# A change to a kernel

A Trainium2 kernel in raw Bass. Each change is traced through the code before it is run; then its result is given, and at the end why.

## The inputs

The reference program's inputs, by name, type and shape:

~~~text
L0_attn_x: float32 [1, 4096, 256]
L0_attn_Wq: float32 [256, 256]
L0_attn_bq: float32 [256]
L0_attn_Wk: float32 [256, 256]
L0_attn_bk: float32 [256]
L0_attn_Wv: float32 [256, 256]
L0_attn_bv: float32 [256]
L0_attn_Wo: float32 [256, 256]
L0_attn_bo: float32 [256]
L0_attn_dp_w1: float32 [256, 128]
L0_attn_dp_b1: float32 [128]
L0_attn_ln_g: float32 [128]
L0_attn_ln_b: float32 [128]
L0_attn_dp_w2: float32 [128, 1]
L0_attn_dp_b2: float32 [1]
L0_attn_g_w1: float32 [1, 16]
L0_attn_g_b1: float32 [16]
L0_attn_g_w2: float32 [16, 1]
L0_attn_g_b2: float32 [1]
L0_ffn_w_shared_in: float32 [256, 512]
L0_ffn_w_shared_out: float32 [256, 256]
L0_ffn_w1_shared: float32 [256, 512]
L0_ffn_w2: float32 [8, 256, 256]
L0_ffn_w_gate: float32 [256, 8]
L0_ffn_gate_bias: float32 [8]
L0_c: float32 [1, 256]
L0_wmod: float32 [256, 1536]
L1_attn_Wq: float32 [256, 256]
L1_attn_Wk: float32 [256, 256]
L1_attn_Wv: float32 [256, 256]
L1_attn_Wb: float32 [256, 4]
L1_attn_Wgamma: float32 [256, 4]
L1_attn_rot_logit: float32 [4]
L1_attn_conv_q: float32 [256, 4]
L1_attn_conv_k: float32 [256, 4]
L1_attn_conv_v: float32 [256, 4]
L1_attn_o_norm_w: float32 [64]
L1_attn_Wo: float32 [256, 256]
L1_attn_frac_conv_w: float32 [4, 256, 2]
L1_attn_frac_gate_w: float32 [256, 1]
L1_attn_frac_gate_b: float32 [1]
L1_attn_mixer_norm_w: float32 [256]
L1_ffn_weight_q: int8 [256, 256]
L1_ffn_weight_scale: float32 [256]
L1_ffn_bias: float32 [256]
L1_c: float32 [1, 256]
L1_wmod: float32 [256, 1536]
~~~

## The kernel

This version passes the check below. Parts that the changes do not touch are left out, as marked.

~~~python
import concourse.bass as bass
from concourse import mybir
from contextlib import ExitStack
F32 = mybir.dt.float32
BF16 = mybir.dt.bfloat16
ACT = mybir.ActivationFunctionType
ALU = mybir.AluOpType
AX = mybir.AxisListType
P = 128
S, E = 4096, 256
T = S // P
G = S // 512
J = 4
EH = E // P
H, DH = 16, 16
HID = 128
# ... lines 17 to 19 left out
class Steps:
    def __init__(self, *names, back=1):
        self.primed = back * len(names)
        self.at = {n: i + 1 for i, n in enumerate(names)}
        self.n = len(names)
    def __call__(self, turn, name):
        return turn * self.n + self.primed + self.at[name]
def bcast(ap, n):
    return ap.rearrange("(o c) -> o c", o=1).broadcast_to([n, ap.shape[0]])
def project_weights(w2):
    flat = w2[:].rearrange("p h e n -> p (h e n)")
    wqk = flat[:, 0:EH * 2 * E].rearrange("p (h i n) -> p h i n", h=EH, i=2)
    wvh = flat[:, EH * 2 * E:EH * (3 * E + HID)].rearrange("p (h n) -> p h n", h=EH)
    end = EH * (3 * E + HID)
    return wqk, wvh, flat[:, end:end + 4], flat[0:1, end + 4:end + 4 + E + HID]
def setup(nc, k, d, sb, sem, x_res, first_weights, xl, wl):
    ld = sem("loaded_weights")
    n_ld = [0]
    def load(q, dst, src):
        q.dma_start(dst, src, allow_slow_non_contiguous=True).then_inc(ld, 16)
        n_ld[0] += 16
# ... lines 41 to 50 left out
    k["ones"] = sb("ones", [P, P], F32)
    with ExitStack() as st:
# ... lines 53 to 61 left out
        a_copied, v_copied, v_done = sem("rows_copied_act"), sem("rows_copied_dve"), sem("mod_done")
        block = st.enter_context(nc.Block())
        @block.sync
        def _(sp):
# ... lines 66 to 69 left out
            wqk, wvh, bqk, bvh = first_weights
# ... lines 71 to 108 left out
                    last = nc.vector.tensor_scalar(k[f"silubc{l}"][:, h, :], k["ones"][:],
                                                   k[f"silu{l}"][:, h:h + 1], None, ALU.mult)
# ... lines 111 to 142 left out
        def _(pe):
# ... lines 144 to 153 left out
            for l, n, at in ((0, 0, 0), (0, 1, 6), (1, 2, 0)):
                for m in range(4):
# ... lines 156 to 168 stand in the diff
            return st.enter_context(nc.sbuf_tensor(f"project_{n}", s, t))
        def ps(n, s, t=F32):
            return st.enter_context(nc.psum_tensor(f"project_{n}", s, t))
        wqk, wvh, bqk, bvh = first_weights
# ... lines 173 to 185 stand in the diff
        block = st.enter_context(nc.Block())
# ... lines 187 to 213 stand in the diff
            act.wait_ge(wl, 16 * 8)
            act.wait_ge(pd, 4)
            def spread(g):
                act.wait_ge(fvd, FV(g, "aggr"))
                nc.scalar.activation(sd[:], mv[:, :, 1], ACT.Sqrt, bias=eps[:]).then_inc(fad, 1)
# ... lines 219 to 261 stand in the diff
                dve.wait_ge(fvd, FV(g, "stats"))
                dve.wait_ge(fad, FA(g - 1, "std"))
                dve.sem_inc(held, 1)
# ... lines 265 to 270 stand in the diff
                dve.wait_ge(fmd, FM(g - 1, "tp"))
                for j in range(J):
                    last = nc.vector.tensor_scalar(xn[:, j, :], xt[:, j, :], mv[:, j, 0:1], rs[:, j:j + 1],
                                                   ALU.subtract, ALU.mult)
# ... lines 275 to 350 stand in the diff
    def __init__(self, sb, sem, qk_dram):
        self.KX, self.QX = sb("head_KX", [P, S], BF16), sb("head_QX", [P, S], BF16)
        self.loaded, self.qk_dram = sem("first_head_loaded"), qk_dram
        self.mask, self.mask_in = sb("head_mask", [P, 2, P]), sem("mask_in")
        self.of_part = [KPARTS.count(p) + QPARTS.count(p) for p in range(3)]
    def load_group(self, sp, p, part, cols, landed):
        for r in range(6):
            if KPARTS[r] == p:
                sp.dma_start(self.KX[DH * r:DH * r + DH, cols], part[0:DH, 2, :]).then_inc(landed, 16)
            if QPARTS[r] == p:
                sp.dma_start(self.QX[DH * r:DH * r + DH, cols], part[0:DH, 0, :]).then_inc(landed, 16)
    def load(self, sp, h, KX, QX, landed):
        for r in range(6):
            sp.dma_start(KX[DH * r:DH * r + DH, :], self.qk_dram[KPARTS[r]][bass.ds(E + h * DH, DH), :])\
                .then_inc(landed, 16)
            sp.dma_start(QX[DH * r:DH * r + DH, :], self.qk_dram[QPARTS[r]][bass.ds(h * DH, DH), :])\
                .then_inc(landed, 16)
class Gate:
    def __init__(self, nc, d, sb, sem, v17, HD):
        self.nc, self.d, self.v17, self.HD = nc, d, v17, HD
        self.rows = sb("gate_rows", [P, 3, HID])
        self.grow = sb("gate_grow", [P, 3, GW])
        self.g2 = sb("gate_g2", [P, 2])
# ... lines 374 to 379 stand in the diff
            sp.dma_start(self.rows[:, i, :], bcast(d[f"L0_attn_{n}"], P)).then_inc(wl, 16)
        sp.dma_start(self.rows[:, 2, :], bcast(d["L0_attn_dp_w2"].rearrange("a o -> (a o)"), P)).then_inc(wl, 16)
        sp.dma_start(self.grow[:, 0, :], bcast(d["L0_attn_g_w1"].rearrange("o a -> (o a)"), P)).then_inc(wl, 16)
        sp.dma_start(self.grow[:, 1, :], bcast(d["L0_attn_g_b1"], P)).then_inc(wl, 16)
# ... lines 384 to 397 stand in the diff
        def sum_over(a, width, done):
            while width > 1:
                width //= 2
                nc.gpsimd.tensor_tensor(a[:, :, 0:width], a[:, :, 0:width], a[:, :, width:2 * width],
                                        ALU.add).then_inc(pd, 1)
                done += 1
                pool.wait_ge(pd, done)
        pool.wait_ge(self.wl, 16 * 8)
        nc.gpsimd.tensor_tensor(HD[:], HD[:], row(0), ALU.mult).then_inc(pd, 1)
        pool.wait_ge(pd, 1)
        nc.gpsimd.tensor_tensor(HD[:], HD[:], row(1), ALU.add).then_inc(pd, 1)
        pool.wait_ge(self.ad, 1)
        nc.gpsimd.tensor_tensor(HD[:], HD[:], row(2), ALU.mult).then_inc(pd, 1)
        pool.wait_ge(pd, 3)
        sum_over(HD, HID, 3)
        nc.gpsimd.tensor_scalar(HD[:, :, 0:1], HD[:, :, 0:1], self.g2[:, 0:1], None, ALU.add).then_inc(pd, 1)
        pool.wait_ge(pd, 11)
        nc.gpsimd.tensor_tensor(G1[:], HD[:, :, 0:1].broadcast_to([P, T, GW]), wide(0), ALU.mult).then_inc(pd, 1)
        pool.wait_ge(pd, 12)
        nc.gpsimd.tensor_tensor(G1[:], G1[:], wide(1), ALU.add).then_inc(pd, 1)
        pool.wait_ge(self.ad, 2)
        nc.gpsimd.tensor_tensor(G1[:], G1[:], wide(2), ALU.mult).then_inc(pd, 1)
# ... lines 420 to 431 stand in the diff
    NPT = 4
    CH = S // 512
# ... lines 434 to 461 left out
    NB = 3
    TURNS = 4
    with ExitStack() as st:
        def sb(n, s, t=F32):
            return st.enter_context(nc.sbuf_tensor(f"attn_{n}", s, t))
# ... lines 467 to 475 stand in the diff
        nmT = sb("nmT", [32, P]); rT = sb("rT", [32, P])
        parts = sb("parts", [32, 3, P], BF16)
        ES = [ps(f"ES{b}", [P, BLK]) for b in range(2)]
        MS = [ps(f"MS{b}", [P, 512]) for b in range(3)]
        OP = ps("OP", [P, 512])
        held = sem("pool_held")
        mask_in, ready = head.mask_in, sem("attn_ready")
        loaded = [head.loaded] + [sem(f"qk_loaded{b}") for b in range(1, NB)]
        max_set = sem("max_set")
        max_scores, max_taken, negmax = sem("max_scores"), sem("max_taken"), sem("negmax")
        split, v_copied, max_rows = sem("max_split"), sem("v_copied"), sem("max_rows")
# ... lines 487 to 492 stand in the diff
            def load(h, b):
                head.load(sp, h, KX[b], QX[b], loaded[b])
            def store(h, s, j, c, landed):
                sp.dma_start(ot_dram[bass.ds(h * (DH + 1), DH + 1), 512 * c:512 * c + 512],
                             OS[s][32 * j:32 * j + DH + 1, :]).then_inc(landed, 16)
            def turn(h, b, more):
                for j in reversed(range(TILES)):
# ... lines 500 to 502 left out
                    if isinstance(h, int) and h == H - 1 and j == TILES - 1:
                        sp.wait_ge(first_out[j], 16 * H + 16)
                        first_loads(sp)
# ... lines 506 to 509 left out
                if more:
                    sp.wait_ge(exp_scores, HALVES * h + HALVES)
                    sp.sem_inc(sheld, 1)
                    load(h + NB, b)
# ... lines 514 to 521 stand in the diff
                for b in range(NB):
                    turn(NB * i + b, b, True)
            for h in range(NB * TURNS, H):
                turn(h, h % NB, h + NB < H)
            for j in range(TILES):
# ... lines 527 to 533 stand in the diff
                nc.gpsimd.tensor_copy(VH[b][:].rearrange("p t (o c) -> p t o c", o=1),
                                      v17[:, :, bass.ds(h, 1), :]).then_inc(v_copied, 1)
                pool.wait_ge(max_taken, taken)
                pool.sem_inc(held, 1)
                nc.gpsimd.tensor_scalar(parts[:, 0, :], nmT[:], 1.0, None, ALU.mult).then_inc(split, 1)
                pool.wait_ge(split, 4 * h + 5)
                nc.gpsimd.tensor_tensor(rT[:], nmT[:], parts[:, 0, :], ALU.subtract).then_inc(split, 1)
                pool.wait_ge(split, 4 * h + 6)
                pool.sem_inc(held, 1)
                nc.gpsimd.tensor_scalar(parts[:, 1, :], rT[:], 1.0, None, ALU.mult).then_inc(split, 1)
                pool.wait_ge(split, 4 * h + 7)
                nc.gpsimd.tensor_tensor(parts[:, 2, :], rT[:], parts[:, 1, :], ALU.subtract).then_inc(split, 1)
                pool.wait_ge(split, 4 * h + 8)
                pool.sem_inc(held, 1)
# ... lines 548 to 559 stand in the diff
            def take_first(h, j, n):
                act.wait_ge(pv_done, STEPS * h + n + 1 + 3 * STEPS)
                act.wait_ge(first_out[j], 16 * h + 16)
                nc.scalar.activation(OS[0][32 * j:32 * j + 32, :], OP[32 * j:32 * j + 32, :],
                                     ACT.Copy).then_inc(o_evac, 1)
            def take_last(h):
                act.wait_ge(pv_done, STEPS * h + 3 * STEPS)
                act.wait_ge(last_out, 64 * h + 64)
# ... lines 568 to 575 stand in the diff
                        take_last(h)
                    if n >= 2 and n - 2 in FIRST_END:
                        take_first(h, FIRST_END[n - 2], n - 2)
                    for half in range(2):
# ... lines 580 to 583 left out
                        nc.scalar.activation(PT[u % NPT][:, 512 - wa:512 + wb], ES[half][:, 512 - wa:512 + wb],
                                             ACT.Exp, scale=DH ** -0.5).then_inc(exp_done, 1)
# ... lines 586 to 621 left out
        def _(pe):
            def max_piece(b, slot, n):
# ... lines 624 to 630 left out
                for g in range(4):
                    r = slice(32 * g, 32 * g + 32)
                    seen = w - 96 + 32 * g if diag else w
                    last = nc.tensor.matmul(MS[slot][r, 0:seen], QX[b][0:ROWS, i * P + 32 * g:i * P + 32 * g + 32],
# ... lines 635 to 640 stand in the diff
            def entry(h, b, r, e):
                slot = (r + e) % 3
# ... lines 643 to 646 left out
                    max_piece(b, slot, e - (e > TURN_AT))
# ... lines 648 to 653 stand in the diff
                    o = o if o == 512 else 512 - w
                    a = 512 * c + 512 - w
                    diag = kt >= 4 * c
                    if diag:
                        for g in range(4):
                            r = slice(32 * g, 32 * g + 32)
                            nc.tensor.matmul(ES[half][r, o:o + 32 * g + 32], k["identb"][:, r],
# ... lines 661 to 682 left out
            def turn(h, i, b, one, two):
                for n in range(STEPS):
# ... lines 685 to 696 left out
                    for half in range(2):
                        if n + 1 < STEPS:
                            scores(h, b, n + 1, half)
                        elif one:
                            scores(h + 1, (b + 1) % NB, 0, half)
# ... lines 702 to 708 left out
            for n in range(NP):
# ... lines 710 to 716 stand in the diff
            for half in range(2):
                scores(0, 0, 0, half)
            for h in range(H):
                turn(h, h // NB, h % NB, h + 1 < H, h + 2 < H)
NEXP = 8
FIRST = G // 2
class FirstGroup:
    def __init__(self, sem, buffer, ot_dram):
        both = buffer[:].rearrange("p (a h n) -> p a h n", a=2, h=EH)
        self.OTg, self.LB = both[:, 0, :, :], both[:, 1, :, :]
        self.ot3 = ot_dram.rearrange("(h r) q -> h r q", r=DH + 1)
        self.ol, self.first_rec, self.divided = sem("attn_loaded"), sem("first_reciprocals"), sem("first_divided")
    def load(self, sp, q, factors):
        cols = bass.ds(q * 512, 512)
        for h in range(EH):
            hs = slice(8 * h, 8 * h + 8)
            sp.dma_start(self.OTg[:, h, :], self.ot3[hs, 0:DH, cols]).then_inc(self.ol, 16)
            sp.dma_start(self.LB[:, h, :], factors[hs, :, cols].broadcast_to([8, DH, 512])).then_inc(self.ol, 16)
    def load_first(self, sp):
# ... lines 736 to 741 left out
def layer0_weights(nc, k, d, sb, sem, x_res, w2):
# ... lines 743 to 746 left out
    wl, scaled = sem("w3_loaded"), sem("w3_scaled")
# ... lines 748 to 771 left out
def layer0_out(nc, k, d, sem, x_res, inv_dram, weights, later_loads, first_group, last_out):
    FV = Steps("att", "x1", "stats", "aggr", "rstd", "xn", back=0)
    FA = Steps("std", "hT", back=0)
    FM = Steps("wo", "tp", back=0)
    V = Steps("lbias", "lmax", "lsub", "esum", "erec", "p", "gt", "eq", "eqm", "cnt", "rank", "w", "s_0", "s_1", "s_2", "s_3",
              *[f"acc_{j}_{e}" for j in range(J) for e in range(NEXP + 1)])
    A = Steps("exp", "sg_0", "sg_1", "sg_2", "sg_3")
    M = Steps("lg", "ab_0", "ab_1", "ab_2", "ab_3",
              *[n for j in range(J) for n in (f"sh_{j}", *[f"ex_{j}_{e}" for e in range(NEXP // 2)])])
    with ExitStack() as st:
        def sb(n, s, t=F32):
            return st.enter_context(nc.sbuf_tensor(f"l0out_{n}", s, t))
        def ps(n, s, t=F32):
            return st.enter_context(nc.psum_tensor(f"l0out_{n}", s, t))
# ... lines 786 to 789 left out
        eps = sb("eps", [P, 1])
# ... lines 791 to 795 left out
        tp = ps("tp", [P, EH, 512]); ring = ps("ring", [P, 4, 512]); shp = ps("shp", [P, 512]); lgp = ps("lgp", [P, 512])
        eps_set = sem("eps_set")
        sums = sem("sums")
        vd, ad, md, held = sem("p3_dve"), sem("p3_act"), sem("p3_pe"), sem("p3_held")
        fvd, fad, fmd = sem("p3_front_dve"), sem("p3_front_act"), sem("p3_front_pe")
# ... lines 801 to 803 left out
        def _(sp):
# ... lines 805 to 812 left out
            def load(g, q):
                sp.wait_ge(fmd, FM(g - 1, "wo"))
                sp.sem_inc(sheld, 1)
                first_group.load(sp, q, inv_rows)
# ... lines 817 to 824 left out
        def _(act):
            act.wait_ge(eps_set, 1)
            def front(g):
# ... lines 828 to 830 left out
                for h in range(EH):
                    last = nc.scalar.activation(hT[:, h, :], tp[:, h, :], ACT.Identity,
                                                bias=k["mod0"][:, 6 + h:7 + h], scale=k["mod0"][:, 8 + h:9 + h])
# ... lines 834 to 851 left out
        def _(dve):
# ... lines 853 to 858 left out
            def residual(g, q):
                xt = x_res[:, bass.ds(q * J, J), :]
# ... lines 861 to 875 left out
            def normalise(g, q):
                xt = x_res[:, bass.ds(q * J, J), :]
                dve.wait_ge(fad, FA(g, "std"))
                nc.vector.reciprocal(rs[:], sd[:]).then_inc(fvd, 1)
                dve.wait_ge(fvd, FV(g, "rstd"))
                for j in range(J):
                    last = nc.vector.tensor_scalar(xn[:, j, :], xt[:, j, :], mv[:, j, 0:1], rs[:, j:j + 1],
                                                   ALU.subtract, ALU.mult)
                last.then_inc(fvd, 1)
# ... lines 885 to 917 left out
            def experts(g, j, q):
                xt = x_res[:, bass.ds(q * J, J), :]
# ... lines 920 to 957 left out
        def _(pe):
            pe.wait_ge(scaled, 2)
            def project(g, first=False):
                if not first:
                    pe.wait_ge(fad, FA(g - 1, "hT"))
                pe.wait_ge(fvd, FV(g, "att"))
                for j in range(J):
                    dst = tp[:, j // 2, (j % 2) * E:(j % 2) * E + E]
                    for h in range(EH):
                        last = nc.tensor.matmul(dst, OTg[:, h, j * P:(j + 1) * P], wo[:, h, :],
                                                start=(h == 0), stop=(h == 1))
                last.then_inc(fmd, 1)
            def turn_over(g):
                pe.wait_ge(fvd, FV(g, "xn"))
                for h in range(EH):
                    for j in range(J):
                        last = nc.tensor.transpose(tp[:, h, j * P:(j + 1) * P], xn[:, j, h * P:(h + 1) * P],
                                                   k["ident"][:])
                last.then_inc(fmd, 1)
            def network(g):
                pe.wait_ge(fad, FA(g, "hT"))
                pe.wait_ge(vd, V(g - 1, f"acc_{J - 1}_0"))
                for j in range(J):
                    dst = lgp[:, j * NEXP:(j + 1) * NEXP]
# ... lines 982 to 1033 left out
def layer1_weights(nc, d, sb, sem):
# ... lines 1035 to 1037 left out
    wl = sem("w4_loaded")
# ... lines 1039 to 1065 left out
    BM = Steps(*[f"nat_{j}" for j in range(J)], *[f"qkT_{j}" for j in range(J)], "G")
# ... lines 1067 to 1069 left out
        def sb(n, s, t=F32):
            return st.enter_context(nc.sbuf_tensor(f"front_{n}", s, t))
        def ps(n, s, t=F32):
            return st.enter_context(nc.psum_tensor(f"front_{n}", s, t))
        wq, wl9, b9, cw, fw, mw, mix, trim, wl = weights
        f1 = sb("f1", [P, EH]); omx = sb("omx", [P, HB])
        st6 = sb("st6", [P, J, 6]); mv = sb("mv", [P, J, 2]); sd = sb("sd", [P, J]); rs = sb("rs", [P, J])
        eps = sb("eps", [P, 2])
# ... lines 1078 to 1090 left out
        tp = ps("tp", [P, 512]); mx = ps("mx", [P, 2, 512]); pr = ps("pr", [P, 2, 512]); nat = ps("nat", [P, 512])
# ... lines 1092 to 1097 left out
        held, sheld, pheld = sem("p4_held"), sem("p4_sp_held"), sem("p4_pool_held")
# ... lines 1099 to 1109 left out
            def load(g):
                for i, table in enumerate((cos_v, sin_v)):
                    for j in range(J):
                        sp.dma_start(cs[:, i, j, :, :], table[:, bass.ds(g * J + j, 1), :].broadcast_to([P, HB, 32]))\
                            .then_inc(csl, 16)
# ... lines 1115 to 1167 left out
            def spread(g):
                act.wait_ge(zvd, ZV(g, "aggr"))
                nc.scalar.activation(sd[:], mv[:, :, 1], ACT.Sqrt, bias=eps[:, 0:1]).then_inc(zad, 1)
            def modulate(g, b):
                for h in range(EH):
                    act.wait_ge(zmd, ZM(g, f"tp_{h}"))
                    if h == 0:
                        act.wait_ge(amd, AM(g - 2, "ftp"))
                    nc.scalar.activation(hT[b][:, h, 0:8], hT[1 - b][:, h, 512:520], ACT.Copy)
                    nc.scalar.activation(hT[b][:, h, 8:], tp[:], ACT.Identity,
                                         bias=k["mod1"][:, h:h + 1], scale=k["mod1"][:, 2 + h:3 + h]).then_inc(zad, 1)
# ... lines 1179 to 1313 left out
            def normalise(g):
                xt = x_res[:, bass.ds(g * J, J), :]
                dve.wait_ge(zad, ZA(g, "std"))
                nc.vector.reciprocal(rs[:], sd[:]).then_inc(zvd, 1)
                dve.wait_ge(zvd, ZV(g, "rstd"))
                for j in range(J):
                    last = nc.vector.tensor_scalar(xn[:, j, :], xt[:, j, :], mv[:, j, 0:1], rs[:, j:j + 1],
                                                   ALU.subtract, ALU.mult)
                last.then_inc(zvd, 1)
# ... lines 1323 to 1347 left out
            def take_values(g, j):
                if j == 0:
                    dve.wait_ge(bod, BO(g, "bt"))
                    dve.wait_ge(xout[1], 16 * g + 16)
                dve.wait_ge(bmd, BM(g, f"nat_{j}"))
                nc.vector.tensor_tensor(vk[:, j, :, 0:DK], vals[:, j % 2, :].rearrange("p (h c) -> p h c", h=HB),
                                        bt4[:, j, :].rearrange("p (h o) -> p h o", o=1)
                                        .broadcast_to([P, HB, DK]), ALU.mult).then_inc(bvd, 1)
# ... lines 1356 to 1466 left out
            def turn_over(g, heads):
                if heads:
                    pe.wait_ge(bad, BA(g - 2, "X_3"))
                for h in range(EH):
                    pe.wait_ge(zvd, ZV(g, "xn"))
                    pe.wait_ge(zad, ZA(g, "hT_0") if h else ZA(g - 1, "hT_1"))
                    for j in range(J):
                        last = nc.tensor.transpose(tp[:, j * P:(j + 1) * P], xn[:, j, h * P:(h + 1) * P], k["ident"][:])
                    last.then_inc(zmd, 1)
# ... lines 1476 to 1591 left out
def recurrence(nc, k, d, sem, x_res, gam, AF, o_all, kn_dram, vk_dram, qk_dram, tt_dram, out):
# ... lines 1593 to 1601 left out
    U = 2
# ... lines 1603 to 1608 left out
    before = [sum(len(column_blocks(r)) for r in range(1, i)) for i in range(C + 1)]
    with ExitStack() as st:
        def sb(n, s, t=F32):
            return st.enter_context(nc.sbuf_tensor(f"delta_{n}", s, t))
        def ps(n, s, t=F32):
            return st.enter_context(nc.psum_tensor(f"delta_{n}", s, t))
# ... lines 1615 to 1641 left out
        on = sb("on", [P, U, E]); oT = sb("oT", [P, EH, U * P])
# ... lines 1643 to 1647 left out
        wl, gm_done, gm_mm, gm_cp = sem("w5_loaded"), sem("gm_done"), sem("gm_mm"), sem("gm_copied")
# ... lines 1649 to 1655 left out
        held, sheld, aheld, theld = (sem(f"p5_{n}_held") for n in ("pool", "sp", "act", "pe"))
# ... lines 1657 to 1782 left out
            def spread(n):
                act.wait_ge(v2, V2(n, "aggr"))
                nc.scalar.activation(sd[:], mv[:, :, 1], ACT.Sqrt, bias=eps[:]).then_inc(a2, 1)
# ... lines 1786 to 2034 left out
        def _(pe):
            pe.wait_ge(gm_done, 2)
            for par in range(2):
                last = nc.tensor.matmul(rp[DK * par:DK * par + DK, 0:T * CT * 2], k["ones"][:, 0:DK],
                                        GM[:, :, par, :, :], start=True, stop=True)
# ... lines 2040 to 2130 left out
            def project(n, j):
                if j == 0:
                    pe.wait_ge(a1, A1(n, "oT"))
                for h in range(EH):
                    last = nc.tensor.matmul(rows[:, j, :], oT[:, h, j * P:(j + 1) * P], wo[:, h, :],
                                            start=(h == 0), stop=(h == 1))
                if j == U - 1:
                    last.then_inc(m1, 1)
# ... lines 2139 to 2221 left out
def build(nc, d, out):
    qk_parts = nc.dram_tensor("qk_parts", [3, 2 * E, S], BF16, kind="Internal").ap()
    ot = nc.dram_tensor("attn_out", [H * (DH + 1), S], F32, kind="Internal").ap()
# ... lines 2225 to 2230 left out
    with ExitStack() as st:
        def sb(n, s, t):
            return st.enter_context(nc.sbuf_tensor(n, s, t))
        def sem(n):
            return st.enter_context(nc.semaphore(n))
        k = {}
        x_res = sb("x_res", [P, T, E], F32)
# ... lines 2238 to 2240 left out
        xl, wl = sem("x_loaded"), sem("w1_loaded")
        first_weights = project_weights(w2)
        setup(nc, k, d, sb, sem, x_res, first_weights, xl, wl)
        with ExitStack() as first:
            def early(n, s, t):
                return first.enter_context(nc.sbuf_tensor(n, s, t))
            weights0, issue0, scale0 = layer0_weights(nc, k, d, early, sem, x_res, w2)
            after_attention = early("after_attention", [P, S // 2], F32)
            last_rows = early("last_rows", [P, 512], F32)
            last_out = sem("last_out")
            first_group = FirstGroup(sem, after_attention, ot)
            def after_max(dve):
                scale0(dve)
                first_group.divide_first(nc, dve)
            with ExitStack() as attn:
                def wide(n, s, t=F32):
                    return attn.enter_context(nc.sbuf_tensor(n, s, t))
                v17 = wide("v17", [P, T, H, DH + 1])
                HD = wide("drift_hidden", [P, T, HID])
# ... lines 2260 to 2268 stand in the diff
        o_all = sb("o_all", [P, T, E], F32)
        recurrence(nc, k, d, sem, x_res, gam, AF, o_all, kn, vk, qk, tt, out)
def constants():
# ... lines 2272 to 2275 left out
    ang = np.arange(S, dtype=np.float32)[:, None] * inv.astype(np.float32)[None, :]
    same = i[:, None] // C == i[None, :] // C
# ... lines 2278 to 2306 left out
~~~

## The check

Each version is built for the chip and then run in the instruction-level simulator with its race detector on. The run must end, and the outputs must be finite and agree with the reference within bounds. A version can fail by a data race, a semaphore race, a deadlock, NaN or inf, wrong values, a read of memory that it has not written, or a refusal by the build. The simulator fills memory that was never written with NaN and refuses most reads of bytes that still belong to an earlier tile.

## Change 1, to the kernel above

~~~diff
--- before.py
+++ after.py
@@ -156,13 +156,15 @@
                     last = nc.tensor.matmul(colp[:, 12 * l + at + m:12 * l + at + m + 1],
                                             line[:, n, m * P:(m + 1) * P], k["ones"][0:1, 0:1], start=True, stop=True)
             last.then_inc(cols_done, 1)
-def project(nc, k, d, sem, x_res, v17, HD, qk_dram, first_weights, xl, wl, gate, head):
+def project(nc, k, d, sem, x_res, HD, qk_dram, first_weights, xl, wl, gate, head, hT):
     FV = Steps("stats", "aggr", "rstd", "xn")
     FA = Steps("std", "hT")
     FM = Steps("tp")
-    V = Steps("r1_0", "r1_1", "r1_2", "r1_3", "v", "haggr", "hrstd", "hn")
-    A = Steps("hi_0", "mid_0", "hi_1", "mid_1", "hi_2", "mid_2", "hi_3", "mid_3", "hstd")
-    M = Steps("qk_0", "qk_1", "qk_2", "qk_3", "vh_0", "vh_1", "vh_2", "vh_3")
+    V = Steps("r1_0", "r1_1", "r1_2", "r1_3")
+    HV = Steps("hstats", "haggr", "hrstd", "hn", back=2)
+    A = Steps("hi_0", "hi_1", "mid_0", "hi_2", "mid_1", "hi_3", "mid_2", "mid_3")
+    HA = Steps("hstd")
+    M = Steps("qk_0", "qk_1", "qk_2", "qk_3", "drift")
     HI, MID, LO = (16 + 16 * n for n in head.of_part)
     with ExitStack() as st:
         def sb(n, s, t=F32):
@@ -173,13 +175,17 @@
         st6 = sb("st6", [P, J, 6]); mv = sb("mv", [P, J, 2]); sd = sb("sd", [P, J]); rs = sb("rs", [P, J])
         hs6 = sb("hs6", [P, J, 6]); hmv = sb("hmv", [P, J, 2]); hsd = sb("hsd", [P, J]); hrs = sb("hrs", [P, J])
         xn = sb("xn", [P, J, E])
-        hT = sb("hT", [P, EH, 512])
-        hi = sb("hi", [P, 4, 512], BF16); mid = sb("mid", [P, 4, 512], BF16); lo = sb("lo", [P, 4, 512], BF16)
-        r1 = sb("r1", [P, 4, 512])
+        hi = [sb(f"hi{b}", [P, 4, 512], BF16) for b in range(2)]
+        mid = [sb(f"mid{b}", [P, 4, 512], BF16) for b in range(2)]
+        lo = sb("lo", [P, 4, 512], BF16)
+        r1 = sb("r1", [P, 2, 512])
         eps = sb("eps", [P, 1])
-        tp = ps("tp", [P, EH, 512]); qkp = ps("qkp", [P, 2, 512]); vhp = ps("vhp", [P, 4, 512])
+        tp = ps("tp", [P, EH, 512]); qkp = ps("qkp", [P, 4, 512]); hp = ps("hp", [P, 2, J, HID])
         vd, ad, md, pd = sem("p1_dve"), sem("p1_act"), sem("p1_pe"), sem("p1_pool")
-        hi_out, mid_out, lo_out = sem("hi_out"), sem("mid_out"), sem("lo_out")
+        hvd, had = sem("p1_drift_dve"), sem("p1_drift_act")
+        hi_out = [sem(f"hi_out{b}") for b in range(2)]
+        mid_out = [sem(f"mid_out{b}") for b in range(2)]
+        lo_out = sem("lo_out")
         fvd, fad, fmd = sem("p1_front_dve"), sem("p1_front_act"), sem("p1_front_pe")
         held = sem("aggr_held")
         sheld = sem("project_sp_held")
@@ -187,27 +193,27 @@
         qk_out = [part.rearrange("(m p) n -> p m n", p=P) for part in qk_dram]
         @block.sync
         def _(sp):
-            for out in (hi_out, mid_out, lo_out):
-                sp.sem_inc(out, 16)
             sp.dma_start(head.mask[:], d["c_mask"].rearrange("a p n -> p a n")).then_inc(head.mask_in, 16)
             gate.load(sp)
-            with sp.Fori(0, G) as g:
+            for g in range(G):
+                b = g % 2
                 cols = bass.ds(g * 512, 512)
                 sp.wait_ge(ad, A(g, "hi_3"))
                 sp.sem_inc(sheld, 1)
-                sp.dma_start(qk_out[0][:, :, cols], hi[:]).then_inc(hi_out, 16)
-                head.load_group(sp, 0, hi, cols, hi_out)
+                sp.dma_start(qk_out[0][:, :, cols], hi[b][:]).then_inc(hi_out[b], 16)
+                head.load_group(sp, 0, hi[b], cols, hi_out[b])
                 sp.wait_ge(ad, A(g, "mid_3"))
                 sp.sem_inc(sheld, 1)
-                sp.dma_start(qk_out[1][:, :, cols], mid[:]).then_inc(mid_out, 16)
-                head.load_group(sp, 1, mid, cols, mid_out)
+                sp.dma_start(qk_out[1][:, :, cols], mid[b][:]).then_inc(mid_out[b], 16)
+                head.load_group(sp, 1, mid[b], cols, mid_out[b])
                 sp.wait_ge(pd, 4 * g + 8)
                 sp.sem_inc(sheld, 1)
                 sp.dma_start(qk_out[2][:, :, cols], lo[:]).then_inc(lo_out, 16)
                 head.load_group(sp, 2, lo, cols, lo_out)
-            sp.wait_ge(hi_out, HI * G + 16)
-            sp.wait_ge(mid_out, MID * G + 16)
-            sp.wait_ge(lo_out, LO * G + 16)
+            for b in range(2):
+                sp.wait_ge(hi_out[b], HI * (G // 2))
+                sp.wait_ge(mid_out[b], MID * (G // 2))
+            sp.wait_ge(lo_out, LO * G)
             sp.sem_inc(head.loaded, 12 * 16)
         @block.scalar
         def _(act):
@@ -219,43 +225,60 @@
             def modulate(g):
                 act.wait_ge(fmd, FM(g, "tp"))
                 for h in range(EH):
-                    last = nc.scalar.activation(hT[:, h, :], tp[:, h, :], ACT.Identity,
+                    last = nc.scalar.activation(hT[g][:, h, :], tp[:, h, :], ACT.Identity,
                                                 bias=k["mod0"][:, h:h + 1], scale=k["mod0"][:, 2 + h:3 + h])
                 last.then_inc(fad, 1)
-            def parts(g, more):
-                for m in range(4):
-                    if m == 2 and more:
-                        spread(g + 1)
-                    act.wait_ge(md, M(g, f"qk_{m}"))
-                    act.wait_ge(hi_out, HI * g + 16)
-                    nc.scalar.activation(hi[:, m, :], qkp[:, m % 2, :], ACT.Identity, bias=bqk[:, m:m + 1])\
-                        .then_inc(ad, 1)
-                    act.wait_ge(vd, V(g, f"r1_{m}"))
-                    act.wait_ge(mid_out, MID * g + 16)
-                    nc.scalar.activation(mid[:, m, :], r1[:, m, :], ACT.Copy).then_inc(ad, 1)
-                act.wait_ge(vd, V(g, "haggr"))
-                nc.scalar.activation(hsd[:], hmv[:, :, 1], ACT.Sqrt, bias=eps[:]).then_inc(ad, 1)
+            def first_part(g, m):
+                act.wait_ge(md, M(g, f"qk_{m}"))
+                if g >= 2:
+                    act.wait_ge(hi_out[g % 2], HI * (g // 2))
+                nc.scalar.activation(hi[g % 2][:, m, :], qkp[:, m, :], ACT.Identity, bias=bqk[:, m:m + 1])\
+                    .then_inc(ad, 1)
+            def second_part(g, m):
+                act.wait_ge(vd, V(g, f"r1_{m}"))
+                if g >= 2:
+                    act.wait_ge(mid_out[g % 2], MID * (g // 2))
+                nc.scalar.activation(mid[g % 2][:, m, :], r1[:, m % 2, :], ACT.Copy).then_inc(ad, 1)
+            def drift_spread(g):
+                act.wait_ge(hvd, HV(g, "haggr"))
+                nc.scalar.activation(hsd[:], hmv[:, :, 1], ACT.Sqrt, bias=eps[:]).then_inc(had, 1)
             act.sem_inc(ad, A.primed)
             act.sem_inc(fad, FA.primed)
+            act.sem_inc(had, HA.primed)
             spread(0)
             modulate(0)
-            for g in range(0, G - 1):
-                parts(g, True)
-                modulate(g + 1)
-            parts(G - 1, False)
+            spread(1)
+            for g in range(G):
+                first_part(g, 0)
+                if g + 1 < G:
+                    modulate(g + 1)
+                first_part(g, 1)
+                second_part(g, 0)
+                if g + 2 < G:
+                    spread(g + 2)
+                first_part(g, 2)
+                second_part(g, 1)
+                first_part(g, 3)
+                if g >= 1:
+                    drift_spread(g - 1)
+                second_part(g, 2)
+                second_part(g, 3)
+            drift_spread(G - 1)
         @block.gpsimd
         def _(pool):
             nc.gpsimd.memset(eps[:], LN_EPS)
-            nc.gpsimd.memset(v17[:, :, :, DH:DH + 1], 1.0).then_inc(pd, 4)
-            with pool.Fori(0, G) as g:
+            nc.gpsimd.memset(gate.v17[:, :, :, DH:DH + 1], 1.0).then_inc(pd, 4)
+            for g in range(G):
                 for m in range(4):
                     pool.wait_ge(ad, A(g, f"mid_{m}"))
-                    pool.wait_ge(lo_out, LO * g + 16)
-                    nc.gpsimd.tensor_tensor(lo[:, m, :], r1[:, m, :], mid[:, m, :], ALU.subtract).then_inc(pd, 1)
+                    if g >= 1:
+                        pool.wait_ge(lo_out, LO * g)
+                    nc.gpsimd.tensor_tensor(lo[:, m, :], r1[:, m % 2, :], mid[g % 2][:, m, :],
+                                            ALU.subtract).then_inc(pd, 1)
         @block.vector
         def _(dve):
-            def normalise(g):
-                xt = x_res[:, bass.ds(g * J, J), :]
+            def statistics(g):
+                xt = x_res[:, J * g:J * g + J, :]
                 for j in range(J):
                     last = nc.vector.bn_stats(st6[:, j, :], xt[:, j, :])
                 last.then_inc(fvd, 1)
@@ -265,6 +288,8 @@
                 for j in range(J):
                     last = nc.vector.bn_aggr(mv[:, j, :], st6[:, j, :])
                 last.then_inc(fvd, 1)
+            def normalise(g):
+                xt = x_res[:, J * g:J * g + J, :]
                 dve.wait_ge(fad, FA(g, "std"))
                 nc.vector.reciprocal(rs[:], sd[:]).then_inc(fvd, 1)
                 dve.wait_ge(fvd, FV(g, "rstd"))
@@ -275,76 +300,87 @@
                 last.then_inc(fvd, 1)
             def rest(g, m):
                 dve.wait_ge(ad, A(g, f"hi_{m}"))
-                dve.wait_ge(pd, 4 * g + m + 1)
-                nc.vector.scalar_tensor_tensor(r1[:, m, :], qkp[:, m % 2, :], bqk[:, m:m + 1], hi[:, m, :],
+                dve.wait_ge(pd, 4 * g + m + 3)
+                nc.vector.scalar_tensor_tensor(r1[:, m % 2, :], qkp[:, m, :], bqk[:, m:m + 1], hi[g % 2][:, m, :],
                                                ALU.add, ALU.subtract).then_inc(vd, 1)
-            def values(g):
+            def drift_statistics(g):
+                dve.wait_ge(md, M(g, "drift"))
                 for j in range(J):
-                    dve.wait_ge(md, M(g, f"vh_{j}"))
-                    nc.vector.tensor_copy(v17[:, bass.ds(g * J + j, 1), :, 0:DH],
-                                          vhp[:, j, 0:E].rearrange("p (o h c) -> p o h c", o=1, c=DH))
-                    last = nc.vector.bn_stats(hs6[:, j, :], vhp[:, j, E:E + HID])
-                last.then_inc(vd, 1)
-                dve.wait_ge(vd, V(g, "v"))
+                    last = nc.vector.bn_stats(hs6[:, j, :], hp[:, g % 2, j, :])
+                last.then_inc(hvd, 1)
+                dve.wait_ge(hvd, HV(g, "hstats"))
                 dve.sem_inc(held, 1)
                 for j in range(J):
                     last = nc.vector.bn_aggr(hmv[:, j, :], hs6[:, j, :])
-                last.then_inc(vd, 1)
-                dve.wait_ge(ad, A(g, "hstd"))
-                nc.vector.reciprocal(hrs[:], hsd[:]).then_inc(vd, 1)
-                dve.wait_ge(vd, V(g, "hrstd"))
+                last.then_inc(hvd, 1)
+            def drift_normalise(g):
+                dve.wait_ge(had, HA(g, "hstd"))
+                nc.vector.reciprocal(hrs[:], hsd[:]).then_inc(hvd, 1)
+                dve.wait_ge(hvd, HV(g, "hrstd"))
                 for j in range(J):
-                    last = nc.vector.tensor_scalar(HD[:, bass.ds(g * J + j, 1), :],
-                                                   vhp[:, j, E:E + HID].rearrange("p (o c) -> p o c", o=1),
+                    last = nc.vector.tensor_scalar(HD[:, J * g + j, :], hp[:, g % 2, j, :],
                                                    hmv[:, j, 0:1], hrs[:, j:j + 1], ALU.subtract, ALU.mult)
-                last.then_inc(vd, 1)
+                last.then_inc(hvd, 1)
             dve.wait_ge(xl, 16 * G)
             dve.sem_inc(fvd, FV.primed)
             dve.sem_inc(vd, V.primed)
+            dve.sem_inc(hvd, HV.primed)
+            statistics(0)
             normalise(0)
-            for g in range(0, G - 1):
-                for m in range(2):
-                    rest(g, m)
-                normalise(g + 1)
-                for m in range(2, 4):
-                    rest(g, m)
-                values(g)
-            for m in range(4):
-                rest(G - 1, m)
-            values(G - 1)
+            statistics(1)
+            normalise(1)
+            for g in range(G):
+                rest(g, 0)
+                if g >= 1:
+                    drift_statistics(g - 1)
+                rest(g, 1)
+                if g + 2 < G:
+                    statistics(g + 2)
+                rest(g, 2)
+                if g + 2 < G:
+                    normalise(g + 2)
+                rest(g, 3)
+                if g >= 1:
+                    drift_normalise(g - 1)
+            drift_statistics(G - 1)
+            drift_normalise(G - 1)
         @block.tensor
         def _(pe):
             def turn_over(g):
                 pe.wait_ge(fvd, FV(g, "xn"))
+                pe.wait_ge(fad, FA(g - 1, "hT"))
                 for h in range(EH):
                     for j in range(J):
                         last = nc.tensor.transpose(tp[:, h, j * P:(j + 1) * P], xn[:, j, h * P:(h + 1) * P],
                                                    k["ident"][:])
                 last.then_inc(fmd, 1)
-            def products(g):
+            def product(g, m):
                 pe.wait_ge(fad, FA(g, "hT"))
-                for m in range(4):
-                    pe.wait_ge(vd, V(g, f"r1_{m - 2}") if m >= 2 else V(g - 1, f"r1_{m + 2}"))
+                pe.wait_ge(vd, V(g - 1, f"r1_{m}"))
+                for h in range(EH):
+                    last = nc.tensor.matmul(qkp[:, m, :], wqk[:, h, m // 2, (m % 2) * P:(m % 2) * P + P],
+                                            hT[g][:, h, :], start=(h == 0), stop=(h == 1))
+                last.then_inc(md, 1)
+            def drift(g):
+                pe.wait_ge(hvd, HV(g - 2, "hn"))
+                for j in range(J):
+                    dst = hp[:, g % 2, j, :]
+                    nc.tensor.matmul(dst, k["ones"][0:1, :], bvh[:, E:], start=True, stop=False)
                     for h in range(EH):
-                        last = nc.tensor.matmul(qkp[:, m % 2, :], wqk[:, h, m // 2, (m % 2) * P:(m % 2) * P + P],
-                                                hT[:, h, :], start=(h == 0), stop=(h == 1))
-                    last.then_inc(md, 1)
-                pe.wait_ge(vd, V(g - 1, "hn"))
-                for j in range(J):
-                    dst = vhp[:, j, 0:E + HID]
-                    nc.tensor.matmul(dst, k["ones"][0:1, :], bvh[:], start=True, stop=False)
-                    for h in range(EH):
-                        last = nc.tensor.matmul(dst, hT[:, h, j * P:(j + 1) * P], wvh[:, h, :],
+                        last = nc.tensor.matmul(dst, hT[g][:, h, j * P:(j + 1) * P], wvh[:, h, E:],
                                                 start=False, stop=(h == 1))
-                    last.then_inc(md, 1)
+                last.then_inc(md, 1)
             pe.wait_ge(wl, 16 * 8)
             pe.sem_inc(md, M.primed)
             pe.sem_inc(fmd, FM.primed)
             turn_over(0)
-            with pe.Fori(0, G - 1) as g:
-                products(g)
-                turn_over(g + 1)
-            products(G - 1)
+            for g in range(G):
+                product(g, 0)
+                if g + 1 < G:
+                    turn_over(g + 1)
+                for m in range(1, 4):
+                    product(g, m)
+                drift(g)
 KPARTS = (0, 0, 0, 1, 1, 2)
 QPARTS = (0, 1, 2, 0, 1, 0)
 class FirstHead:
@@ -374,6 +410,7 @@
         self.G1 = sb("gate_G1", [P, T, GW])
         self.gate = sb("gate_gate", [P, T])
         self.wl, self.pd, self.ad = sem("gate_loaded"), sem("gate_pool"), sem("gate_act")
+        self.held = sem("gate_held")
     def load(self, sp):
         d, wl = self.d, self.wl
         for i, n in enumerate(("ln_g", "ln_b")):
@@ -384,14 +421,16 @@
         sp.dma_start(self.grow[:, 2, :], bcast(d["L0_attn_g_w2"].rearrange("a o -> (a o)"), P)).then_inc(wl, 16)
         sp.dma_start(self.g2[:, 0:1], bcast(d["L0_attn_dp_b2"], P)).then_inc(wl, 16)
         sp.dma_start(self.g2[:, 1:2], bcast(d["L0_attn_g_b2"], P)).then_inc(wl, 16)
-    def on_act(self, act):
+    def hidden_on_act(self, act):
         act.wait_ge(self.pd, 2)
         self.nc.scalar.activation(self.HD[:], self.HD[:], ACT.Gelu).then_inc(self.ad, 1)
+    def wide_on_act(self, act):
         act.wait_ge(self.pd, 13)
         self.nc.scalar.activation(self.G1[:], self.G1[:], ACT.Gelu).then_inc(self.ad, 1)
+    def gate_on_act(self, act):
         act.wait_ge(self.pd, 18)
         self.nc.scalar.activation(self.gate[:], self.G1[:, :, 0], ACT.Tanh, bias=self.g2[:, 1:2]).then_inc(self.ad, 1)
-    def on_pool(self, pool):
+    def on_pool(self, pool, values_taken, pairs):
         nc, HD, G1, pd = self.nc, self.HD, self.G1, self.pd
         row = lambda i: self.rows[:, i:i + 1, :].broadcast_to([P, T, HID])
         wide = lambda i: self.grow[:, i:i + 1, :].broadcast_to([P, T, GW])
@@ -420,12 +459,14 @@
         pool.wait_ge(pd, 14)
         sum_over(G1, GW, 14)
         pool.wait_ge(self.ad, 3)
+        pool.wait_ge(values_taken, pairs)
+        pool.sem_inc(self.held, 1)
         vv = self.v17[:, :, :, 0:DH]
         nc.gpsimd.tensor_tensor(vv, vv, self.gate[:].rearrange("p (t o c) -> p t o c", o=1, c=1)
                                 .broadcast_to([P, T, H, DH]), ALU.mult).then_inc(pd, 1)
         pool.wait_ge(pd, 19)
 def attention(nc, k, d, sem, v17, qk_dram, ot_dram, gate, later_loads, after_max, after_attention, last_rows, last_out,
-              first_loads, head):
+              first_loads, head, first_weights, hT, PT, QX2):
     ROWS = 6 * DH
     MAXR = ROWS + 3
     BLK = 1024
@@ -467,9 +508,8 @@
         def ps(n, s, t=F32):
             return st.enter_context(nc.psum_tensor(f"attn_{n}", s, t))
         KX = [head.KX, sb("KX1", [P, S], BF16), after_attention[:].bitcast(BF16)]
-        QX = [head.QX] + [sb(f"QX{b}", [P, S], BF16) for b in range(1, NB)]
+        QX = [head.QX, sb("QX1", [P, S], BF16), QX2]
         VH = [sb(f"VH{b}", [P, T, DH + 1]) for b in range(NB)]
-        PT = [sb(f"PT{b}", [P, BLK]) for b in range(NPT)]
         OS = [sb("OS0", [P, 512]), last_rows]
         maskf = head.mask; maskb = sb("maskb", [P, 2, P], BF16)
         pm = [sb(f"pm{b}", [P, T, 8]) for b in range(NB)]; nm = sb("nm", [P, T])
@@ -487,6 +527,10 @@
         exp_scores, exp_done, pv_done = sem("exp_scores"), sem("exp_done"), sem("pv_done")
         o_evac, first_out = sem("o_evac"), [sem(f"first_out{j}") for j in range(TILES)]
         sheld = sem("attn_sp_held")
+        v_made, v_taken = sem("values_made"), sem("values_taken")
+        wvh, bvh = first_weights[1], first_weights[3]
+        PAIRS = T // 2
+        values_at = {3 + 7 * t // 2: t for t in range(T)}
         block = st.enter_context(nc.Block())
         @block.sync
         def _(sp):
@@ -514,8 +558,9 @@
             for j in range(TILES):
                 sp.sem_inc(first_out[j], 16)
             sp.sem_inc(last_out, 128)
-            for b in range(1, NB):
-                load(b, b)
+            load(1, 1)
+            sp.wait_ge(v_taken, PAIRS)
+            load(2, 2)
             if later_loads:
                 later_loads(sp)
             with sp.Fori(0, TURNS) as i:
@@ -527,7 +572,7 @@
                 sp.wait_ge(first_out[j], 16 * H + 16)
         @block.gpsimd
         def _(pool):
-            for b in range(NB):
+            for b in range(2):
                 nc.gpsimd.memset(KX[b][ROWS:MAXR, :], 1.0).then_inc(ready, 1)
             def split_max(h, b, taken):
                 pool.wait_ge(pv_done, STEPS * h + STEPS)
@@ -548,12 +593,13 @@
                 for r in range(3):
                     pool.dma_start(QX[b][ROWS + r:ROWS + r + 1, :].rearrange("o (t c) -> o t c", c=P),
                                    parts[:, r, :]).then_inc(max_rows, 16)
-            if gate:
-                pool.wait_ge(ready, NB + 1)
-                gate.on_pool(pool)
+            pool.wait_ge(ready, 3)
+            gate.on_pool(pool, v_taken, PAIRS)
             pool.sem_inc(split, 4)
             for h in range(H - 1):
                 split_max(h, h % NB, entry_count(h + 1, TURN_AT) + 1)
+                if h == 0:
+                    nc.gpsimd.memset(KX[2][ROWS:MAXR, :], 1.0).then_inc(ready, 1)
             split_max(H - 1, (H - 1) % NB, entry_count(H, 0) + 1)
         @block.scalar
         def _(act):
@@ -568,8 +614,19 @@
                 nc.scalar.activation(OS[1][:], OP[:], ACT.Copy).then_inc(o_evac, 1)
             act.wait_ge(mask_in, 16)
             nc.scalar.activation(maskb[:], maskf[:], ACT.Copy).then_inc(max_set, 1)
-            if gate:
-                gate.on_act(act)
+            def take_values(v):
+                act.wait_ge(v_made, v + 1)
+                nc.scalar.activation(v17[:, 2 * v:2 * v + 2, :, 0:DH],
+                                     ES[v // 2 % 2][:, v % 2 * 512:v % 2 * 512 + 512]
+                                     .rearrange("p (t h c) -> p t h c", t=2, c=DH), ACT.Copy).then_inc(v_taken, 1)
+            for v in range(PAIRS):
+                take_values(v)
+                if v == 5:
+                    gate.hidden_on_act(act)
+                if v == 11:
+                    gate.wide_on_act(act)
+                if v == 13:
+                    gate.gate_on_act(act)
             for h in range(H):
                 for n in range(STEPS):
                     if n == 1:
@@ -635,6 +692,18 @@
                                             KX[b][0:ROWS, 512 * c:512 * c + seen], start=not diag, stop=True,
                                             skip_group_check=True)
                 last.then_inc(max_scores, 1)
+            def values(t):
+                v, g, j = t // 2, t // J, t % J
+                if v >= 4 and t % 2 == 0:
+                    pe.wait_ge(v_taken, v - 3)
+                o = v % 2 * 512 + t % 2 * E
+                dst = ES[v // 2 % 2][:, o:o + E]
+                nc.tensor.matmul(dst, k["ones"][0:1, :], bvh[:, 0:E], start=True, stop=False)
+                for h in range(EH):
+                    last = nc.tensor.matmul(dst, hT[g][:, h, j * P:(j + 1) * P], wvh[:, h, 0:E],
+                                            start=False, stop=(h == 1))
+                if t % 2:
+                    last.then_inc(v_made, 1)
             def turn_max(h, slot):
                 pe.wait_ge(negmax, h + 1)
                 nc.tensor.transpose(MS[slot][0:T, 0:P], nm[:], k["ident"][:]).then_inc(max_scores, 1)
@@ -648,6 +717,8 @@
             def scores(h, b, n, half):
                 if n == 0 and half == 0:
                     pe.wait_ge(max_rows, 48 * h + 48)
+                    if h == 2:
+                        pe.wait_ge(ready, NB + 1)
                 if not (isinstance(h, int) and h == 0 and n == 0):
                     pe.wait_ge(exp_done, HALVES * h + 2 * n + half - 1)
                 for _, c, kt, w, o in halves(n, half):
@@ -710,7 +781,10 @@
                 if n >= 3:
                     pe.wait_ge(max_taken, n - 2)
                 max_piece(0, n % 3, n)
-            pe.wait_ge(ready, NB + 1)
+                if n in values_at:
+                    values(values_at[n])
+            pe.wait_ge(v_taken, PAIRS)
+            pe.wait_ge(ready, 3)
             pe.wait_ge(loaded[1], LOADS)
             for e in range(share[AHEAD]):
                 entry(1, 1, 0, e)
@@ -2260,9 +2334,14 @@
                 gate = Gate(nc, d, wide, sem, v17, HD)
                 parts = [qk_parts[i] for i in range(3)]
                 head = FirstHead(wide, sem, parts)
-                project(nc, k, d, sem, x_res, v17, HD, parts, first_weights, xl, wl, gate, head)
+                PT = [wide(f"attn_PT{b}", [P, 1024]) for b in range(4)]
+                QX2 = wide("attn_QX2", [P, S], BF16)
+                hT = [a[:].rearrange("p (h n) -> p h n", h=EH) for a in PT]
+                hT += [a[:, o:o + 1024].rearrange("p (h n) -> p h n", h=EH)
+                       for a in (QX2[:].bitcast(F32), after_attention) for o in (0, 1024)]
+                project(nc, k, d, sem, x_res, HD, parts, first_weights, xl, wl, gate, head, hT)
                 attention(nc, k, d, sem, v17, parts, ot, gate, issue0, after_max, after_attention, last_rows, last_out,
-                          first_group.load_first, head)
+                          first_group.load_first, head, first_weights, hT, PT, QX2)
             weights1, issue1 = layer1_weights(nc, d, early, sem)
             layer0_out(nc, k, d, sem, x_res, inv, weights0, issue1, first_group, last_out)
             layer1_front(nc, k, d, sem, x_res, gam, kn, vk, am, AF, qk, weights1, weights0[1], weights0[2])
~~~

### Trace

1. Hunks in order.
- `project` signature: `hT` passed in; `Steps` V, HV (back=2), A (reordered), HA, M (`drift`).
- Buffers: `hi`, `mid` doubled; `r1` 2 slots; `qkp` 4 banks, `hp` 2 banks; semaphores `hvd`, `had`, `hi_out[b]`, `mid_out[b]`.
- SP: priming removed, loop unrolled, new final counts.
- ACT: `first_part`, `second_part`, `drift_spread`, new order.
- POOL: `lo` from `r1[:, m % 2]`, `mid[g % 2]`.
- DVE: `statistics`/`normalise` split, `rest` waits `4g+m+3`, drift pair on `hp`.
- PE: `turn_over` gains a wait; `product`, `drift`.
- `Gate`: `held`, `on_act` split in three, wait on `values_taken`.
- `attention`: `PT`, `QX2` passed in; `v_made`, `v_taken`, `values_at`; load 2 delayed; `KX[2]` memset moved; `take_values`, `values` on `ES`; waits on `ready`.
- `build`: `hT` aliases `PT[0..3]`, `QX2`, `after_attention`.

2. Shapes and PSUM. `tp` 2 banks, `qkp` 4, `hp` 2·4·128·4 B = 4096 B = 2 banks: 8 in all. `hT`: four of 1024 fp32 from `PT`, two from `QX2` (4096 bf16 = 2048 fp32), two from `after_attention` (2048 fp32): 8 = G. SBUF: `hi`, `mid` add 8 KiB, `r1` and local `hT` give back 8 KiB, but `PT` (16 KiB) and `QX2` (8 KiB) are now live during `project`. Visible then per partition, among others, in KiB: `x_res` 32, `after_attention` 8, `last_rows` 2, `v17` 34, `HD` 16, `head` 17, `PT`+`QX2` 24, locals about 28.5: about 162 for these. `w2` and the layer-0 weights are left out, so the total cannot be formed. In `attention` the same 24 KiB only moved scope, and there `KX1`, `QX1`, `VH`, `OS0`, `pm` take about 28 KiB, near the locals of `project`.

3. `r1` two slots. `pd` starts at 4, and `lo(g,m)` brings it to 4g+m+5. `rest(g,m)` overwrites the slot used two steps earlier, whose `lo` gives 4g+m+3: exactly the wait. For g=0: m=0 waits 3, m=1 waits 4, both met by the memset; m=2 waits 5 = `lo(0,0)`. For (7,3): 34 = `lo(7,1)`. ACT's read of that slot precedes `lo` through `pool.wait_ge(ad, A(g, f"mid_{m}"))`. The memset's single +4 meets a wait of 3 unambiguously.

4. `ad` order. ACT issues hi_0, hi_1, mid_0, hi_2, mid_1, hi_3, mid_2, mid_3 per group, the order of `A`. `fad`: std0, hT0, std1, hT1, std2, …, as `FA` wants. `fvd`: stats, aggr, rstd, xn per group in sequence. `hvd` primed 8: `HV(-2,"hn")`=4, `HV(-1,"hn")`=8, `HV(0,"hstats")`=9. `md`: four products then drift, five per group.

5. Is there a cycle? In group g ACT runs `modulate(g+1)` needing `turn_over(g+1)`, which needs `xn(g+1)` (DVE, group g−1) and `hT(g)`. `normalise(g+2)` waits `FM(g+1,"tp")`, issued after `product(g,0)`, and `spread(g+2)`, which needs `statistics(g+2)` after `rest(g,1)`. `rest(g,2)` needs hi_2 and `lo(g,0)` from mid_0; both precede nothing that waits on `rest(g,2)`. `drift_spread(g-1)` needs `haggr(g-1)`, issued after `rest(g,0)`. `product(g+1,m)` needs `r1_m(g)`. `drift(g)` needs `hn(g-2)` from DVE group g−1. Every wait points backwards.

6. Statistics buffers. `statistics(g+2)` writes `mv` after `normalise(g+1)` read it. Between them stands `dve.wait_ge(fvd, FV(g, "stats"))`, a count past `xn(g+1)`. ACT's read of `mv` is covered by `FA(g - 1, "std")`. `sd` is rewritten by `spread(g+2)` after `aggr(g+2)`, past `rstd(g+1)`. `hmv` is rewritten after `HV(g,"hstats")`, past `hn(g-1)`; ACT's read of it for g−1 is covered by `HA(g-1,"hstd")` in `drift_normalise(g-1)`. `hs6` is rewritten after the wait on `hrstd(g-1)`, past `haggr(g-1)`. `hrs` is rewritten after the `hstats(g)` wait.

7. PSUM banks in `project`. `qkp[:, m]`: PE writes after `V(g-1,"r1_m")`, which followed hi_m; ACT reads after `qk_m`, DVE after hi_m. `tp`: the new `FA(g - 1, "hT")` wait holds the transposes behind ACT's read. `hp` bank g%2: DVE alone reads it, after `M(g,"drift")`; PE rewrites after `hn(g-2)`. Four groups share a bank in sequence, each finished before the next `start=True`; the Trainium skill, PSUM — Partial Sum Buffer, states that such a start clears bits and leaves data.

8. Output DMAs. `hi[b]` is rewritten after `HI * (g // 2)`: g=2 waits HI (group 0), g=7 waits 3·HI (groups 1, 3, 5). SP issues group g's DMAs only after hi_3(g), so no later increments mix in. DVE's read of `hi[b]` for g−2 is covered through `product(g,m)` waiting on `r1_m(g-1)`. POOL's read of `mid[b]` for g−2 is covered by `rest(g,m)` waiting `pd` ≥ 4g+m+3 > 4g+m−3, then `second_part` waiting on `vd`. `lo_out`: LO·g, final LO·8; `hi_out[b]` final 4·HI.

9. `values_at`. Keys 3+7t//2: 3, 6, 10, …, t=31 gives 111, all distinct. `NP` is left out; a causal count of 512-wide chunks over 32 tiles gives 4·(1+…+8) = 144, above 111.

10. `ES` as value buffer. Pair v uses `ES[v//2%2]`, half v%2: four banks, period 4. PE waits `v_taken ≥ v-3`, that is take v−4 done. ACT reads after `v_made ≥ v+1`, raised by the odd tile. `scores(0,0,0,half)` follows `pe.wait_ge(v_taken, PAIRS)`. The bias matmul has K=1, N=256 on partition 0.

11. Gate interleave. After take 5 ACT waits `pd` 2, which needs `ready` 3 and `wl` only. After takes 11 and 13 it waits 13 and 18, which need `ad` 1 and 2, already issued. POOL then waits `ad` 3 and `v_taken` 16; takes 14 and 15 need only PE, whose waits on `v_taken` are at most 12. The scaling of `v17` follows all copies.

12. `ready`. Two memsets give 2; the third increment sits in left-out lines, as the old `NB + 1` = 4 with three memsets implies. The `KX[2]` memset gives 4. It cannot meet the waits for 3: POOL issues it after its own wait, and after `split_max(0)`, whose `max_taken` count needs PE past `pe.wait_ge(ready, 3)`.

13. Aliases. `QX2` and `after_attention` (`hT[4..7]`) are overwritten by `load(2, 2)` after `sp.wait_ge(v_taken, PAIRS)`, which follows `v_made` 16 on the last matmul; the Trainium skill, TensorE: Matmul & The Clock Gate, states matmuls end in program order. The memset of `KX[2][96:99]` follows POOL's same wait, and touches rows the load (0:96) does not. `max_piece` reads `0:ROWS` only; `scores` for h=2 waits `ready` 4. `QX[2]` rows 96:99 are written in `split_max(2)`, later still. `PT` is written by Exp after ACT's take 15. `later_loads` now issues later, waiting on nothing that blocks the values. Each `hT[g]` is fully written by `modulate(g)` before any read.

14. Forecast. No printed line shows a race, cycle or miscount. The riskiest new access is `load(2, 2)` over `hT[4..7]`, closed by `sp.wait_ge(v_taken, PAIRS)`; next is the two-slot `r1`, closed by `4 * g + m + 3`. The open points are the SBUF total, the value of `NP` and the reads through aliased views. A pass is expected.

Verdict before the run: it passes the check (chance of passing: 70 in 100).

### Result

The version failed with a data race.

~~~text
RaceCondition: Serialization hazard (Pool instruction with Q7 core 0 writing SBUF partitions 96-111 then Pool instruction with Q7 core 6 writing SBUF partitions 96-111): the earlier instruction is Pool instruction #71 and engine Pool is only synchronized with Pool instructions through #67 when the current instruction issues; two Q7 cores both reading, or both writing, the same 16 SBUF partitions at the same time can corrupt data and hang the Pool engine (seen on trn2 hardware). Make the Pool engine wait for the earlier instruction's completion before it issues the current one.
Earlier instruction:
I-1983 :  PL Memset out=[dt.bfloat16@after_attention_set+393216:[[4096, 3], [1, 4096]]] mode=Const constant=16256  update:S[attn_ready]++1
Current instruction:
I-1985 :  PL TensorCopy wait:S[pv_done]>=72 out=[dt.float32@attn_VH1_set:[[544, 128], [1, 544]]] in=[dt.float32@v17_set+17:[[8704, 128], [272, 32], [1, 17]]]  update:S[v_copied]++1
~~~

## Trying a fix

The message names two successive Pool compute instructions: #71, the memset of `KX[2][ROWS:MAXR, :]` (the earlier one), and the `tensor_copy` into `VH1` that opens `split_max(1)`. Pool cores are counted from the operand's start partition, so the 3-row memset at partition 96 runs on core 0, while core 6 writes 96-111 in the 128-partition copy. Pool's last completed wait on its own work is `split` 4h+8 in `split_max(0)`, before the memset; `pv_done` >= 72 says nothing about the memset. The change moved this memset from the start, where a `ready` wait followed, into the loop. A wait on its completion must follow it: `ready` = 4, since Pool already saw 3. The two remaining early memsets share core 0 and are followed by `pool.wait_ge(ready, 3)`.

~~~diff
--- before.py
+++ after.py
@@ -601,4 +601,5 @@
                 if h == 0:
                     nc.gpsimd.memset(KX[2][ROWS:MAXR, :], 1.0).then_inc(ready, 1)
+                    pool.wait_ge(ready, NB + 1)
             split_max(H - 1, (H - 1) % NB, entry_count(H, 0) + 1)
         @block.scalar
~~~

Pool now sees `ready` at 4, which only the completed memset can bring, before the `VH1` copy issues, so cores 0 and 6 no longer overlap. The memset depends on nothing later, so no cycle arises, and no count changes. The memset itself follows the `split` wait that covers the earlier compute work. A later fault that the first one hid, in the head-2 loads or in code left out, is the remaining risk. Chance of passing: 84 in 100.

The patched version passed the check.

The run confirms that Pool's wait for 4 on `ready` orders the memset before the copy; the patched version was not run on a chip. The patch cures the fault and keeps every part of the change. It gives up only the overlap of that one memset with the copy that opens `split_max(1)`. That "only the completed memset" brings `ready` to 4 rests on the third increment, in left-out lines. The same wait could stand before that copy.

## Why change 1 failed

The rule that decides the case is in the message: two Q7 cores must not both write, or both read, the same 16 partitions at once, even in different tensors. The Trainium skill, GPSIMD Engine Reference, adds that consecutive Pool instructions are no barrier between cores. Before the change, Pool's own `pool.wait_ge(ready, NB + 1)` stood between all three memsets and its later work. The message reports corruption and hangs on trn2 hardware; no chip run is shown.

The trace in hindsight. Step 13 closed the moved memset with "follows POOL's same wait, and touches rows the load (0:96) does not". That tested what precedes the memset and which rows the load fills; step 12 tested only its count on `ready`. No step looked at the POOL instruction after it. Step 14's "No printed line shows a race, cycle or miscount" was therefore false, and its list of open points left this pair out.

The printed code held a sign: the old `pool.wait_ge(ready, NB + 1)` covered all three memsets on POOL itself, while the failing version's `pool.wait_ge(ready, 3)` covers two, and of the printed lines only PE's wait under `if h == 2` asks for the last increment. The patched version gives POOL that wait again.

Step 5's clause that `hi_2` and `lo(g,0)` "precede nothing that waits on `rest(g,2)`" has the order reversed: `second_part(g, 2)` waits on `r1_2` and comes after both. What rules out a cycle there is that nothing ahead of them waits on `rest(g,2)`.

The recounted `pd`, `hvd` and DMA counts of steps 3, 4 and 8 hold.

To carry over. When a GpSimd compute instruction is added or moved, or a POOL wait is taken away, count the cores of each instruction from its operand's start partition. Where two POOL instructions let different cores both write, or both read, the same group of 16 partitions, even in different tensors, check that POOL waits on the earlier one's completion before it issues the later one.
